# A change to a kernel

A Trainium2 kernel in raw Bass. Each change is traced through the code before it is run; then its result is given, and at the end why.

## The inputs

From the reference program:

~~~python
kernel_name = 'mk_adaln_ffn_d1_seqx_r8_59e4d1'
~~~

The reference program's inputs, by name, type and shape:

~~~text
x: float32 [16, 128, 256]
cond_2048: float32 [16, 256]
L0_cond_ada_w: float32 [256, 1536]
L0_cond_ada_b: float32 [1536]
L0_cond_qkv_w: float32 [256, 6144]
L0_cond_qkv_b: float32 [6144]
L0_cond_out_w: float32 [2048, 256]
L0_cond_out_b: float32 [256]
L0_cond_ffn_w1: float32 [256, 1024]
L0_cond_ffn_b1: float32 [1024]
L0_cond_ffn_w2: float32 [1024, 256]
L0_cond_ffn_b2: float32 [256]
L0_ffn_attn_norm_w: float32 [256]
L0_ffn_q_w: float32 [2048, 256]
L0_ffn_k_w: float32 [512, 256]
L0_ffn_v_w: float32 [512, 256]
L0_ffn_o_w: float32 [256, 2048]
L0_ffn_q_norm_w: float32 [128]
L0_ffn_k_norm_w: float32 [128]
L0_ffn_ffn_norm_w: float32 [256]
L0_ffn_gate_w: float32 [8, 256]
L0_ffn_wg: float32 [8, 176, 256]
L0_ffn_wu: float32 [8, 176, 256]
L0_ffn_wd: float32 [8, 256, 176]
~~~

## The kernel

This version passes the check below. Parts that the changes do not touch are left out, as marked.

~~~python
import concourse.bass as bass
from concourse import mybir
from contextlib import ExitStack
F32 = mybir.dt.float32
F32R = mybir.dt.float32r
BF16 = mybir.dt.bfloat16
ALU = mybir.AluOpType
ACT = mybir.ActivationFunctionType
X = mybir.AxisListType.X
B, T, D = 16, 128, 256
P = 128
KD = D // P
# ... lines 13 to 15 left out
H, DH = 16, 128
HKV = 4
REP = H // HKV
F1 = 1024
NF = F1 // P
E, I = 8, 176
# ... lines 22 to 24 left out
KB = 1024
def program(nc, ins, out):
    ctx = ExitStack()
    with ctx:
        place = {}
        cursor = [16512]
        def sb(name, shape, dtype=F32, at=None):
            size = 4 if dtype in (F32, F32R) else 2
            for n in shape[1:]:
                size *= n
            size = -(-size // 32) * 32
            if at is None:
                at = cursor[0]
                cursor[0] += size
            place[name] = (at, at + size)
            return nc.alloc_sbuf_tensor_at(name, shape, dtype, offset=at)
# ... lines 41 to 49 left out
        ident = sb("ident", [P, P])
# ... lines 51 to 62 left out
        nmax = sb("nmax", [P, 2, GB])
        rsum = sb("rsum", [P, 2, GB])
        rinv = sb("rinv", [P, 2, GB])
        W = cursor[0]
# ... lines 67 to 73 left out
        wo_hi = sb("wo_hi", [P, H, D], F32R, at=W + 96 * KB)
        wo_lo = sb("wo_lo", [P, H, D], F32R, at=W + 112 * KB)
        wo_raw = sb("wo_raw", [P, H, D], at=W + 112 * KB)
        q1 = sb("q1", [P, 2, GT], at=WORK)
        k1 = sb("k1", [P, 2, GT], at=WORK + 4 * KB)
        v1 = sb("v1", [P, 2, GB, 2 * DH], at=WORK + 8 * KB)
        p1 = sb("p1", [P, 2, GB, T], at=WORK + 16 * KB)
        pt1 = sb("pt1", [P, GT], at=WORK + 20 * KB)
        o1_hi = sb("o1_hi", [P, 2, GT], F32R, at=WORK + 22 * KB)
        o1_lo = sb("o1_lo", [P, 2, GT], F32R, at=WORK + 26 * KB)
        ada_w = sb("ada_w", [P, KD, 6 * D], at=W + 16 * KB)
        cond_t = sb("cond_t", [P, KD, B], at=WORK + 30 * KB)
        gb1 = sb("gb1", [P, D], at=WORK + 30 * KB + 512)
        ada_bg = sb("ada_bg", [B, 2, D], at=W + 28 * KB)
        gates = sb("gates", [B, 2, D], at=W + 30 * KB)
        w1_hi = sb("w1_hi", [P, NF, KD, P], F32R, at=W + 16 * KB)
        w1_lo = sb("w1_lo", [P, NF, KD, P], F32R, at=W)
        w1_raw = sb("w1_raw", [P, NF, KD, P], at=W)
        w2_hi = sb("w2_hi", [P, NF, D], F32R, at=W + 24 * KB)
        w2_lo = sb("w2_lo", [P, NF, D], F32R, at=W + 8 * KB)
        w2_raw = sb("w2_raw", [P, NF, D], at=W + 8 * KB)
        gb2 = sb("gb2", [P, D], at=W + 114 * KB)
        hf = sb("hf", [P, 2, GT], at=WORK)
        h_hi = sb("h_hi", [P, 2, GT], F32R, at=WORK + 4 * KB)
        h_lo = sb("h_lo", [P, 2, GT], F32R, at=WORK + 8 * KB)
        wq_hi = sb("wq_hi", [P, KD, H * DH], F32R, at=W + 32 * KB)
        wq_lo = sb("wq_lo", [P, KD, H * DH], F32R, at=W + 48 * KB)
        wq_raw = sb("wq_raw", [P, KD, H * DH], at=W + 48 * KB)
        wkv_hi = sb("wkv_hi", [P, KD, 2 * HKV * DH], F32R, at=W + 64 * KB)
        wkv_lo = sb("wkv_lo", [P, KD, 2 * HKV * DH], F32R, at=W + 72 * KB)
        wkv_raw = sb("wkv_raw", [P, KD, 2 * HKV * DH], at=W + 72 * KB)
        wo2_hi = sb("wo2_hi", [P, H, D], F32R, at=W + 80 * KB)
        wo2_lo = sb("wo2_lo", [P, H, D], F32R, at=W + 96 * KB)
        wo2_raw = sb("wo2_raw", [P, H, D], at=W + 96 * KB)
        W2 = W + 112 * KB
        qr = sb("qr", [P, 2, REP * DH], at=W2)
        rb = sb("rb", [P, REP * DH], at=W2 + 4 * KB)
        sq = sb("sq", [P, REP * DH], at=W2 + 6 * KB)
        kr = sb("kr", [P, HKV * DH], at=W2 + 8 * KB)
        kb = sb("kb", [P, HKV * DH], at=W2 + 10 * KB)
        ksq = sb("ksq", [P, HKV * DH], at=W2 + 12 * KB)
        q_t = sb("q_t", [P, 2, REP * T], at=W2 + 14 * KB)
        k_t = sb("k_t", [P, 2, HKV * T], at=W2 + 18 * KB)
        v_hi = sb("v_hi", [P, 2, HKV * DH], F32R, at=W2 + 22 * KB)
        v_lo = sb("v_lo", [P, 2, HKV * DH], F32R, at=W2 + 26 * KB)
        p2 = sb("p2", [P, 2, REP, T], at=W2 + 30 * KB)
        pt_hi = sb("pt_hi", [P, REP * T], F32R, at=W2 + 34 * KB)
        pt_lo = sb("pt_lo", [P, REP * T], F32R, at=W2 + 36 * KB)
        o2_hi = sb("o2_hi", [P, REP * T], F32R, at=W2 + 38 * KB)
# ... lines 123 to 130 stand in the diff
        q_ve = sb("q_ve", [P, 2, REP], at=small + 32)
        rq = sb("rq", [P, 4, REP], at=small + 64)
        k_ms = sb("k_ms", [P, HKV], at=small + 128)
# ... lines 134 to 139 stand in the diff
        rw = sb("rw", [P, KD, E], at=W + 28 * KB)
        before = sb("before", [P, E, E], at=W + 28 * KB + 256)
        gt = sb("gt", [P, GB, E, E], at=W + 28 * KB + 512)
        eq = sb("eq", [P, GB, E, E], at=W + 29 * KB + 512)
        probs = sb("probs", [P, B, E], at=W2 + 47 * KB)
        pick = sb("pick", [P, GB, E], at=W + 30 * KB + 640)
        r4 = sb("r4", [P, 4, GB], at=W + 30 * KB + 768)
        comb = sb("comb", [P, B, E], at=W + 31 * KB)
        lt = sb("lt", [E, GT], at=place["gate"][0])
        wu_hi = sb("wu_hi", [P, NR, KD, P], F32R, at=W + 32 * KB)
        wu_lo = sb("wu_lo", [P, NR, KD, P], F32R, at=W + 65 * KB)
        wu_raw = sb("wu_raw", [P, NR, KD, P], at=W + 65 * KB)
        wd_hi = sb("wd_hi", [P, NR, D], F32R, at=W + 54 * KB)
        wd_lo = sb("wd_lo", [P, NR, D], F32R, at=W + 43 * KB)
        wd_raw = sb("wd_raw", [P, NR, D], at=W + 43 * KB)
        sg = sb("sg", [P, 2, GT], at=W2)
        em = sb("em", [P, 2, GT], at=W2 + 4 * KB)
        e_hi = sb("e_hi", [P, 2, GT], F32R, at=W2 + 8 * KB)
        e_lo = sb("e_lo", [P, 2, GT], F32R, at=W2 + 12 * KB)
        x0 = sb("x0", [P, GB, D], at=W2 + 16 * KB)
        y = sb("y", [P, GB, D], at=W2 + 20 * KB)
        ct = [sb(f"ct{r}", [E, GT], at=W2 + (42 if r == 0 else 22 + 2 * r) * KB) for r in range(NG)]
        cw = [sb(f"cw{i}", [P, GT], at=W + (76 + 2 * i if i < 2 else 18 + 2 * i if i < 5 else 70 + 2 * i) * KB)
              for i in range(NR)]
        bank = [ctx.enter_context(nc.psum_tensor(f"bank{i}", [P, 512], F32)) for i in range(8)]
        ct_dram = nc.dram_tensor("combination_scratch", (NG, E, GT), F32).ap()
        gates_dram = nc.dram_tensor("gates_scratch", (B, 2, D), F32).ap()
        d_x = [sem(f"d_x{g}") for g in range(NG)]
        d_first, d_small = sem("d_first"), sem("d_small")
        d_ada1, d_ada2 = sem("d_ada1"), sem("d_ada2")
        d_pair = [sem(f"d_pair{c}") for c in range(H // 2)]
        d_gout = sem("d_gout")
        d_gate = sem("d_gate")
        d_wq, d_wkv, d_oproj, d_rope = sem("d_wq"), sem("d_wkv"), sem("d_oproj"), sem("d_rope")
        d_wg, d_wu, d_wd, d_rw, d_xin = sem("d_wg"), sem("d_wu"), sem("d_wd"), sem("d_rw"), sem("d_xin")
        d_w1, d_w2, d_b2 = sem("d_w1"), sem("d_w2"), sem("d_b2")
        d_out = sem("d_out")
        consts, ada_p, ada_s, bq_s = sem("consts"), sem("ada_p"), sem("ada_s"), sem("bq_s")
        w_hi1, w_lo1 = sem("w_hi1"), sem("w_lo1")
        w_lo1p = sem("w_lo1p")
        def lo1(c, i):
            return (w_lo1p, 3 * c + i + 1) if c < 2 else (w_lo1, 3 * (c - 2) + i + 1)
        w_hi2, w_lo2 = sem("w_hi2"), sem("w_lo2")
        n_bn, n_st, n_ve, n_rs, n_xn, n_tp, n_ev = (
            sem(f"n_{x}") for x in ("bn", "st", "ve", "rs", "xn", "tp", "ev"))
        n_m2 = sem("n_m2")
        c_hi, c_lo = sem("c_hi"), sem("c_lo")
        a_qp, a_kp, a_vp, a_sp, a_tp, a_pvp, a_op = (
            sem(f"a_{x}") for x in ("qp", "kp", "vp", "sp", "tp", "pvp", "op"))
        a_q, a_k, a_v, a_mx, a_ex, a_ri, a_pn, a_pt, a_oh, a_ol = (
# ... lines 190 to 193 left out
        w_hi3, w_lo3, g_tab, g_mask = sem("w_hi3"), sem("w_lo3"), sem("g_tab"), sem("g_mask")
        g_kp, g_vp, g_qp, g_tp, g_qtp, g_op, g_pvp, g_ktp, g_sp = (
            sem(f"g_{x}") for x in ("kp", "vp", "qp", "tp", "qtp", "op", "pvp", "ktp", "sp"))
        g_ex, g_ksq, g_sq, g_ph, g_vh, g_qt, g_oh, g_kt = (
            sem(f"g_{x}") for x in ("ex", "ksq", "sq", "ph", "vh", "qt", "oh", "kt"))
        g_x, g_mx, g_nb, g_kb, g_qb, g_ks, g_kr, g_pl, g_ss, g_ri, g_vl, g_ol = (
            sem(f"g_{x}") for x in ("x", "mx", "nb", "kb", "qb", "ks", "kr", "pl", "ss", "ri", "vl", "ol"))
        g_ka, g_rk, g_kv, g_qr, g_rq, g_qv, g_pn = (
            sem(f"g_{x}") for x in ("ka", "rk", "kv", "qr", "rq", "qv", "pn"))
# ... lines 203 to 221 left out
        class Step:
# ... lines 223 to 228 left out
            def live(self, k):
                return self.had(k) and self.u - k < 4 * GB
            def had(self, k):
                return self.u >= k or not self.first
# ... lines 233 to 256 left out
        def span(t, k, g, b0=0, nb=GB):
            return t[:, k, bass.ds((g * GB + b0) * T, nb * T)]
# ... lines 259 to 261 left out
        def _(sp):
# ... lines 263 to 321 left out
            def load_weights(g, i):
                for e, first, end in segments(i):
                    sp.dma_start(cw[i][first:end].unsqueeze(1),
# ... lines 325 to 356 left out
        def _(pool):
            nc.gpsimd.memset(neg_half[:], -0.5).then_inc(consts, 1)
            nc.gpsimd.memset(ident[:], 0.0).then_inc(consts, 1)
            nc.gpsimd.memset(eps[:], EPS).then_inc(consts, 1)
            pool.wait_ge(consts, 3)
            nc.gpsimd.affine_select(out=ident[:], in_=ident[:], compare_op=ALU.not_equal, fill=1.0, base=0,
                                    pattern=[[-1, P]], channel_multiplier=1).then_inc(consts, 1)
            def norm(n, rms=False):
                pool.wait_ge(n_st, n + 1)
                nc.gpsimd.tensor_tensor(vare[:], mv[:, :, 1], eps[:, 0:GB], ALU.add).then_inc(n_ve, 1)
                if rms:
                    nc.gpsimd.tensor_tensor(mean2[:], mv[:, :, 0], mv[:, :, 0], ALU.mult).then_inc(n_m2, 1)
                    pool.wait_ge(n_m2, 2 * (n - 2 * NG) + 1)
                    pool.wait_ge(n_ve, n + 1)
                    nc.gpsimd.tensor_tensor(vare[:], vare[:], mean2[:], ALU.add).then_inc(n_m2, 1)
# ... lines 372 to 379 left out
            def residual_bias(r, g, gb):
                pool.wait_ge(d_gate, 16 * (r + 1))
                for b in range(GB):
                    nc.gpsimd.tensor_tensor(gb[:], gate[:, b], obias[:], ALU.mult).then_inc(r_gb, 1)
                    xs = xres[:, bass.ds(g * GB + b, 1), :].rearrange("p a d -> p (a d)")
                    pool.wait_ge(r_gb, GB * r + b + 1)
                    nc.gpsimd.tensor_tensor(xs, xs, gb[:], ALU.add).then_inc(r_b, 1)
                    if b < GB - 1:
                        pool.wait_ge(r_b, GB * r + b + 1)
            def normalise(n, h):
                pool.wait_ge(a_ri, n + 1)
                nc.gpsimd.tensor_tensor(p1[:, h % 2], p1[:, h % 2],
                                        rinv[:, h % 2].unsqueeze(2).broadcast_to([P, GB, T]),
                                        ALU.mult).then_inc(a_pn, 1)
# ... lines 394 to 412 left out
            nc.gpsimd.memset(mask_f[:], 0.0).then_inc(g_mask, 1)
            pool.wait_ge(g_mask, 1)
            nc.gpsimd.affine_select(out=mask_f[:], in_=mask_f[:], compare_op=ALU.is_ge, fill=-1e30, base=0,
# ... lines 416 to 427 left out
            def step(s):
                n, new_seq = s.n, s.new() and s.kv == 0
                if new_seq:
                    pool.wait_ge(g_kb, s.seq + 1)
                    nc.gpsimd.tensor_tensor(kr[:], kr[:], kb[:], ALU.add).then_inc(g_ka, 1)
                if s.new():
                    pool.wait_ge(g_qb, n + 1)
                    nc.gpsimd.tensor_tensor(qr[:, s.u % 2], qr[:, s.u % 2], rb[:], ALU.add).then_inc(g_qr, 1)
                if s.live(3):
                    pool.wait_ge(g_ri, n - 2)
                    nc.gpsimd.tensor_tensor(p2[:, (s.u - 3) % 2], p2[:, (s.u - 3) % 2],
                                            rinv[:, (s.u - 3) % 2].unsqueeze(2).broadcast_to([P, REP, T]),
                                            ALU.mult).then_inc(g_pn, 1)
                if s.new():
                    pool.wait_ge(g_ss, n + 1)
                    if s.had(2):
                        pool.wait_ge(g_rq, n - 1)
                    nc.gpsimd.tensor_tensor(q_ve[:, s.u % 2], q_ms[:, s.u % 2], eps[:, 0:REP], ALU.add).then_inc(g_qv, 1)
                    pool.wait_ge(g_qv, n + 1)
                    if s.had(4):
                        pool.wait_ge(g_ex, n - 3)
                    nc.gpsimd.tensor_tensor(rq[:, s.u % 4], q_ve[:, s.u % 2], neg_half[:, 0:REP], ALU.pow).then_inc(g_rq, 1)
                if new_seq:
                    pool.wait_ge(g_ks, s.seq + 1)
                    if s.had(4):
                        pool.wait_ge(g_rk, s.seq)
                    nc.gpsimd.tensor_tensor(k_ve[:], k_ms[:], eps[:, 0:HKV], ALU.add).then_inc(g_kv, 1)
# ... lines 455 to 463 left out
        def _(act):
# ... lines 465 to 467 left out
            def router_exp(r):
                act.wait_ge(t_v0, 2 * r + 2)
                of_group = probs[:, bass.ds(r * GB, GB), :]
                nc.scalar.activation(of_group, of_group, ACT.Exp).then_inc(t_ex, 1)
# ... lines 472 to 485 left out
            nc.scalar.activation(bqkv[:, 0], bqkv[:, 0], ACT.Copy, scale=SCALE).then_inc(bq_s, 1)
            split_pair(0)
            def exps(n, h):
# ... lines 489 to 491 left out
                for b in range(GB):
                    last = nc.scalar.activation(p1[:, h % 2, b], bank[3][:, b * T:(b + 1) * T], ACT.Exp,
                                                bias=nmax[:, h % 2, b:b + 1], accum_out=rsum[:, h % 2, b:b + 1])
# ... lines 495 to 501 left out
            def attention1(g, first):
                for h in range(H):
# ... lines 504 to 514 left out
                    nc.scalar.activation(q1[:, h % 2], bank[0][:], ACT.Identity, scale=SCALE,
# ... lines 516 to 562 left out
                for f in range(NF):
                    m = g * NF + f
                    if f == 0 and not first:
                        act.wait_ge(n_ev, 2 * (NG + g + 1))
                        act.wait_ge(f_up, m)
                        cur(NG + g, g)
                    if f == 1 and first:
                        o_hi(n - 1, H - 1)
                    if f >= 1 or not first:
                        h_round(m - 1, (f - 1) % NF, first)
                    act.wait_ge(f_up, m + 1)
                    if f == 0 and first:
                        act.wait_ge(a_sp, n)
                    if f >= 2 or not first:
                        act.wait_ge(f_l, m - 1)
                    nc.scalar.activation(hf[:, f % 2], bank[f % 2][:], ACT.Gelu, bias=b1[:, f:f + 1]).then_inc(f_g, 1)
                    if f == 1 and first:
                        split2(1, 1)
                    if f == 4 and not first:
                        split_out(g - 1)
                    if f == 6:
                        if first:
                            act.wait_ge(a_op, n)
                        split3(g)
            ffn1(0, True)
            with act.Fori(1, NG) as g:
                ffn1(g, False)
            def gate_silu(n, i):
                act.wait_ge(m_gp, n + 1)
                nc.scalar.activation(sg[:, i % 2], bank[i % 2][:], ACT.Silu).then_inc(m_sg, 1)
            def combination_out(r):
                act.wait_ge(t_ctp, r + 1)
                nc.scalar.activation(ct[r][:], bank[4][0:E, :], ACT.Copy).then_inc(t_ct, 1)
                act.wait_ge(t_ct, r + 1)
                act.dma_start(ct_dram[r], ct[r][:]).then_inc(d_ct[r], 16)
            def step(s):
                n, new_seq = s.n, s.new() and s.kv == 0
                if s.u == 0:
                    act.wait_ge(n_ev, 2 * (2 * NG + s.g + 1))
                    if s.first:
                        act.wait_ge(f_up, NG * NF)
                        act.wait_ge(c_lo, KD * 2 * NG)
                    else:
                        act.wait_ge(g_qp, n)
                    cur(2 * NG + s.g, s.g)
                    if s.first:
                        h_round(NG * NF - 1, NF - 1, False)
                if s.live(3):
                    act.wait_ge(g_nb, n - 2)
# ... lines 612 to 618 stand in the diff
                    last.then_inc(g_ex, 1)
                if new_seq:
                    act.wait_ge(g_kb, s.seq + 1)
                    if s.had(4):
                        act.wait_ge(g_ks, s.seq)
                    nc.scalar.activation(ksq[:], bank[1][:], ACT.Square, scale=SCALE).then_inc(g_ksq, 1)
                if s.new():
                    act.wait_ge(g_qb, n + 1)
                    if s.had(1):
                        act.wait_ge(g_ss, n)
                    nc.scalar.activation(sq[:], bank[0][:], ACT.Square, scale=SCALE).then_inc(g_sq, 1)
                if s.u == 13 and not s.first:
                    router_exp(s.g - 1)
                if s.live(5):
                    act.wait_ge(g_pvp, n - 4)
                    if s.had(6):
                        act.wait_ge(g_op, n - 5)
                    nc.scalar.activation(o2_hi[:], bank[6][:], ACT.Copy).then_inc(g_oh, 1)
                if s.live(1):
                    act.wait_ge(g_qtp, n)
                    if s.had(3):
                        act.wait_ge(g_sp, n - 2)
                    nc.scalar.activation(q_t[:, (s.u - 1) % 2], bank[4][:], ACT.Copy).then_inc(g_qt, 1)
                if s.u == 11 and not s.first:
                    logits_copy(s.g - 1, bank[2])
                if s.live(4):
                    act.wait_ge(g_tp, n - 3)
                    if s.had(5):
                        act.wait_ge(g_pvp, n - 4)
                    nc.scalar.activation(pt_hi[:], bank[5][:], ACT.Copy).then_inc(g_ph, 1)
                if new_seq:
                    act.wait_ge(g_vp, s.seq + 1)
                    if s.first and s.u == 0:
                        act.wait_ge(f_dp, NG * NF)
                    if s.had(8):
                        act.wait_ge(g_pvp, 4 * (s.seq - 1))
                    nc.scalar.activation(v_hi[:, s.b % 2], bank[2][:], ACT.Copy).then_inc(g_vh, 1)
                if s.new() and s.kv == 1:
                    act.wait_ge(g_ktp, s.seq + 1)
                    if s.had(8):
                        act.wait_ge(g_sp, 4 * (s.seq - 1))
                    nc.scalar.activation(k_t[:, s.b % 2], bank[1][:], ACT.Copy).then_inc(g_kt, 1)
                if s.first and s.u == 3:
                    split_out(NG - 1)
                if s.first and s.u >= WG_STEP:
                    act.wait_ge(d_wg, 16)
                    nc.scalar.activation(wg_hi[:, s.u - WG_STEP], wg_raw[:, s.u - WG_STEP], ACT.Copy).then_inc(w_hi4, 1)
                if s.u == 4 * GB + 1:
                    act.wait_ge(n_ev, 2 * (3 * NG + 1))
# ... lines 668 to 709 left out
        def _(dve):
# ... lines 711 to 718 left out
            def norm_apply(n, g):
                dve.wait_ge(n_rs, n + 1)
                for b in range(GB):
                    last = nc.vector.tensor_scalar(xn[:, b], xres[:, bass.ds(g * GB + b, 1), :].rearrange("p a d -> p (a d)"),
                                                   mv[:, b, 0:1], rstd[:, b:b + 1], ALU.subtract, ALU.mult)
                last.then_inc(n_xn, 1)
            def norm_apply_rms(n, g):
                dve.wait_ge(n_rs, n + 1)
                for b in range(GB):
                    last = nc.vector.tensor_scalar(xn[:, b], xres[:, bass.ds(g * GB + b, 1), :].rearrange("p a d -> p (a d)"),
                                                   rstd[:, b:b + 1], None, ALU.mult)
                last.then_inc(n_xn, 1)
            def norm_weight(n, g, k, kind, src):
                dve.wait_ge(n_tp, 2 * n + k + 1)
                nc.vector.tensor_scalar(span(act_t, k, g), src[:], norm_w[:, kind, k:k + 1], None,
                                        ALU.mult).then_inc(n_ev, 1)
            def norm_ada(n, g, k, kind, src):
                dve.wait_ge(n_tp, 2 * n + k + 1)
                for b in range(GB):
                    last = nc.vector.tensor_scalar(span(act_t, k, g, b, 1), src[:, b * T:(b + 1) * T],
                                                   ada_t[:, 2 * kind + 1, k, bass.ds(g * GB + b, 1)],
                                                   ada_t[:, 2 * kind, k, bass.ds(g * GB + b, 1)], ALU.mult, ALU.add)
                last.then_inc(n_ev, 1)
            def routing_part(r, part, src=None):
                p = probs[:, bass.ds(r * GB, GB), :]
                wide = [P, GB, E]
                if part == 0:
                    lg = src[:, 0:GB * E].rearrange("p (b e) -> p b e", b=GB)
                    dve.wait_ge(t_ltp, r + 1)
                    nc.vector.tensor_reduce(r4[:, 0], lg, X, ALU.max).then_inc(t_v0, 1)
                    dve.wait_ge(t_v0, 2 * r + 1)
                    nc.vector.tensor_tensor(p, lg, r4[:, 0].unsqueeze(2).broadcast_to(wide), ALU.subtract).then_inc(t_v0, 1)
# ... lines 751 to 757 left out
                if part == 1:
                    dve.wait_ge(t_ex, r + 1)
                    inc(nc.vector.tensor_reduce(r4[:, 1], p, X, ALU.add))
# ... lines 761 to 763 left out
                    inc(nc.vector.tensor_tensor(p, p, r4[:, 2].unsqueeze(2).broadcast_to(wide), ALU.mult))
                    after()
                    pj = p.unsqueeze(2).broadcast_to([P, GB, E, E])
                    pe_ = p.unsqueeze(3).broadcast_to([P, GB, E, E])
                    nc.vector.tensor_tensor(gt[:], pj, pe_, ALU.is_gt)
                    inc(nc.vector.tensor_tensor(eq[:], pj, pe_, ALU.is_equal))
                if part == 2:
                    after()
                    inc(nc.vector.tensor_tensor(eq[:].rearrange("p b e j -> p b (e j)"), eq[:].rearrange("p b e j -> p b (e j)"),
                                                before[:].rearrange("p e j -> p (e j)").unsqueeze(1)
                                                .broadcast_to([P, GB, E * E]), ALU.mult))
                    after()
                    inc(nc.vector.tensor_tensor(gt[:], gt[:], eq[:], ALU.add))
                    after()
                    inc(nc.vector.tensor_reduce(pick[:], gt[:], X, ALU.add))
                if part == 3:
                    picked = comb[:, bass.ds(r * GB, GB), :]
                    after()
                    inc(nc.vector.scalar_tensor_tensor(out=p, in0=pick[:], scalar=2.0, in1=p,
                                                       op0=ALU.is_lt, op1=ALU.mult))
                    after()
                    inc(nc.vector.tensor_reduce(r4[:, 3], p, X, ALU.add))
                    after()
                    inc(nc.vector.tensor_scalar(r4[:, 0], r4[:, 3], 1e-9, None, ALU.add))
# ... lines 788 to 791 left out
                    nc.vector.tensor_tensor(picked, p, r4[:, 1].unsqueeze(2).broadcast_to(wide),
                                            ALU.mult).then_inc(t_cb, 1)
# ... lines 794 to 798 left out
            def residual_scale(r, j):
                dve.wait_ge(r_b, GB * (r + 1))
                nc.vector.tensor_tensor(gate[:, 2 * j:2 * j + 2], bank[6 + j][:].rearrange("p (b d) -> p b d", b=2),
                                        gate[:, 2 * j:2 * j + 2], ALU.mult).then_inc(r_mul, 1)
            def residual_add(r, g):
                for j in range(2):
                    xs = xres[:, bass.ds(g * GB + 2 * j, 2), :]
                    dve.wait_ge(r_mul, 2 * r + j + 1)
                    nc.vector.tensor_tensor(xs, xs, gate[:, 2 * j:2 * j + 2], ALU.add).then_inc(r_x, 1)
            def ada_vectors(chunks):
                for i, c in chunks:
                    for k in range(KD):
                        nc.vector.tensor_scalar(ada_t[:, i, k], bank[7][:, (i * KD + k) * B:(i * KD + k + 1) * B],
                                                ada_bt[:, c * KD + k:c * KD + k + 1], float(i % 2),
                                                ALU.add, ALU.add).then_inc(ada_s, 1)
# ... lines 814 to 828 left out
            def row_max(n, h):
                dve.wait_ge(a_sp, n + 1)
                nc.vector.tensor_reduce(nmax[:, h % 2], bank[3][:].rearrange("p (b s) -> p b s", b=GB), X, ALU.max,
                                        negate=True).then_inc(a_mx, 1)
# ... lines 833 to 840 left out
            def o_lo(n, h):
                dve.wait_ge(a_oh, n + 1)
                nc.vector.scalar_tensor_tensor(out=o1_lo[:, h % 2], in0=bank[5][:], scalar=bqkv[:, 2, h:h + 1],
                                               in1=o1_hi[:, h % 2].bitcast(F32), op0=ALU.add,
                                               op1=ALU.subtract).then_inc(a_ol, 1)
            def attention1(g, first):
                for h in range(H):
# ... lines 848 to 873 left out
                    nc.vector.tensor_scalar(k1[:, h % 2], bank[1][:], bqkv[:, 1, h:h + 1], None, ALU.add).then_inc(a_k, 1)
                    if first and h == 2:
# ... lines 876 to 878 left out
                        nc.vector.tensor_tensor(gates[:], bank[6][0:B, :].rearrange("b (c d) -> b c d", c=2), ada_bg[:],
                                                ALU.add).then_inc(ada_s, 1)
# ... lines 881 to 919 left out
            split2(0, 1)
            p_t(n - 1)
            split2(1, 0)
            o_lo(n - 1, H - 1)
            def h_rest(m, f, first):
                dve.wait_ge(f_h, m + 1)
                if f >= 2 or not first:
                    dve.wait_ge(f_dp, m - 1)
                elif f == 0:
                    dve.wait_ge(a_pvp, n - 2)
                nc.vector.tensor_tensor(h_lo[:, f % 2], hf[:, f % 2], h_hi[:, f % 2].bitcast(F32),
                                        ALU.subtract).then_inc(f_l, 1)
            def ffn1(g, first):
                done = NG - 1 if first else g - 1
                for f in range(NF):
                    m = g * NF + f
                    if f == 0 and not first:
                        cur_rest(NG + g, g)
                    if f == 4:
                        dve.wait_ge(n_bn, 2 * NG + g)
                    if f == 2:
                        if first:
                            dve.wait_ge(a_op, n)
                        else:
                            dve.wait_ge(f_dp, m - 2)
                        residual_scale(NG + g - 1, 0)
                        residual_scale(NG + g - 1, 1)
                    if f >= 1 or not first:
                        h_rest(m - 1, (f - 1) % NF, first)
                    if f == 1 and first:
                        split2(1, 1)
                    if f == 2:
                        residual_add(NG + g - 1, done)
                        dve.wait_ge(r_x, 2 * (NG + g))
                    if f == 4:
                        norm_sums()
                        if not first:
                            split_out(g - 1)
                    if f == 3:
                        norm_stats(done)
                    if f == 5 and first:
                        norm_apply(2 * NG - 1, done)
                    if f == 5 and not first:
                        norm_apply_rms(2 * NG + g - 1, done)
                    if f == 6:
                        split3(g)
                        if first:
                            dve.wait_ge(d_rope, 32)
                            for i in range(4):
                                nc.vector.scalar_tensor_tensor(out=rope[:, i], in0=rope[:, i], scalar=SCALE if i < 2 else 1.0,
# ... lines 970 to 978 stand in the diff
                                norm_ada(2 * NG - 1, done, k, 1, bank[2 + k])
                            else:
                                norm_weight(2 * NG + g - 1, done, k, 0, bank[2 + k])
# ... lines 982 to 988 stand in the diff
                    dve.wait_ge(sem_, value)
                nc.vector.tensor_tensor(out_cos.rearrange("p (h d) -> p h d", d=DH), heads,
                                        rope[:, table].unsqueeze(1).broadcast_to([P, 4, DH]), ALU.mult)
                for sem_, value in sin_free:
                    dve.wait_ge(sem_, value)
                nc.vector.tensor_tensor(out_sin.rearrange("p (h c d) -> p h c d", c=2, d=DH // 2),
                                        src.rearrange("p (h c d) -> p h c d", c=2, d=DH // 2)[:, :, ::-1, :],
                                        rope[:, table + 1].rearrange("p (c d) -> p c d", c=2).unsqueeze(1)
                                        .broadcast_to([P, 4, 2, DH // 2]), ALU.mult).then_inc(done, 1)
            def step(s):
                n, new_seq, prev = s.n, s.new() and s.kv == 0, 3 * NG + s.g - 1
                done = NG - 1 if s.first else s.g - 1
                if s.u == 0:
                    cur_rest(2 * NG + s.g, s.g)
                if s.first and s.u == 0:
                    dve.wait_ge(r_b, GB * 2 * NG)
                    h_rest(NG * NF - 1, NF - 1, False)
                if s.first and s.u == 2:
                    dve.wait_ge(f_dp, NG * NF)
                    residual_scale(2 * NG - 1, 0)
                    residual_scale(2 * NG - 1, 1)
                if s.first and s.u == 5:
                    residual_add(2 * NG - 1, NG - 1)
                if s.first and s.u == 14:
                    dve.wait_ge(m_sel, 2)
                if s.u == 7:
                    if s.first:
                        dve.wait_ge(r_x, 4 * NG)
# ... lines 1017 to 1028 stand in the diff
                if new_seq:
                    free = [(g_ktp, s.seq)] if s.had(4) else []
                    rotate(kr[:], kb[:], bank[1][:], 2, [(g_kp, s.seq + 1)] + free, free, g_kb)
                if s.u == 7:
                    dve.wait_ge(n_bn, prev + 1)
                if s.new() and s.kv == 1:
                    dve.wait_ge(g_rk, s.seq + 1)
                    dve.wait_ge(g_ka, s.seq + 1)
                    kh = kr[:].rearrange("p (h d) -> p h d", d=DH)
                    nc.vector.tensor_tensor(kh, kh, rk[:].unsqueeze(2).broadcast_to([P, HKV, DH]),
                                            ALU.mult).then_inc(g_kr, 1)
                if s.u == 12 and not s.first:
                    routing_part(s.g - 1, 0, bank[2])
                if s.new():
                    rotate(qr[:, s.u % 2], rb[:], bank[0][:], 0,
                           [(g_qp, n + 1)] + ([(g_qtp, n - 1)] if s.had(2) else []),
                           [(g_qr, n)] if s.had(1) else [], g_qb)
                if s.live(3):
                    dve.wait_ge(g_ex, n - 2)
                    nc.vector.reciprocal(rinv[:, (s.u - 3) % 2], rsum[:, (s.u - 3) % 2]).then_inc(g_ri, 1)
                if s.u == 7:
                    norm_sums()
                if new_seq:
                    dve.wait_ge(g_ksq, s.seq + 1)
                    nc.vector.tensor_reduce(k_ms[:], ksq[:].rearrange("p (h d) -> p h d", d=DH), X,
                                            ALU.add).then_inc(g_ks, 1)
                if s.new():
                    dve.wait_ge(g_sq, n + 1)
                    if s.had(2):
                        dve.wait_ge(g_rq, n - 1)
                    nc.vector.tensor_reduce(q_ms[:, s.u % 2], sq[:].rearrange("p (h d) -> p h d", d=DH), X,
                                            ALU.add).then_inc(g_ss, 1)
                if s.live(5):
                    dve.wait_ge(g_oh, n - 4)
                    nc.vector.tensor_tensor(o2_lo[:], bank[6][:], o2_hi[:].bitcast(F32), ALU.subtract).then_inc(g_ol, 1)
                if s.kv == 1 and s.had(9):
                    dve.wait_ge(g_op, 4 * (s.seq - 1))
                    xs = xres[:, bass.ds(s.seq - 2, 1), :].rearrange("p a d -> p (a d)")
                    nc.vector.tensor_tensor(xs, xs, bank[7][:, 0:D], ALU.add).then_inc(g_x, 1)
                if s.live(4):
                    dve.wait_ge(g_ph, n - 3)
                    nc.vector.tensor_tensor(pt_lo[:], bank[5][:], pt_hi[:].bitcast(F32), ALU.subtract).then_inc(g_pl, 1)
                if new_seq:
                    dve.wait_ge(g_vh, s.seq + 1)
                    nc.vector.tensor_tensor(v_lo[:, s.b % 2], bank[2][:], v_hi[:, s.b % 2].bitcast(F32),
                                            ALU.subtract).then_inc(g_vl, 1)
                if s.u == 9:
                    norm_apply_rms(prev, done)
                if s.u == 10:
                    for k in range(KD):
# ... lines 1079 to 1104 left out
            def experts(g, first):
                last_norm = 4 * NG - 1
                for i in range(NR):
# ... lines 1108 to 1115 left out
                    nc.vector.tensor_tensor(sg[:, i % 2], sg[:, i % 2], bank[2 + i % 2][:], ALU.mult).then_inc(m_su, 1)
# ... lines 1117 to 1122 left out
                    nc.vector.tensor_tensor(em[:, i % 2], sg[:, i % 2], cw[i][:], ALU.mult).then_inc(m_em, 1)
# ... lines 1124 to 1143 left out
            def result(g):
# ... lines 1145 to 1147 left out
                for j in range(2):
                    nc.vector.tensor_tensor(y[:, 2 * j:2 * j + 2], bank[6 + j][:].rearrange("p (b d) -> p b d", b=2),
                                            xres[:, bass.ds(g * GB + 2 * j, 2), :], ALU.add).then_inc(m_y, 1)
            def result_input(g):
                dve.wait_ge(d_xin, 16 * (g + 1))
                dve.wait_ge(m_y, 4 * g + 2)
                for j in range(2):
                    nc.vector.tensor_tensor(y[:, 2 * j:2 * j + 2], y[:, 2 * j:2 * j + 2], x0[:, 2 * j:2 * j + 2],
                                            ALU.add).then_inc(m_y, 1)
# ... lines 1157 to 1163 left out
        def _(pe):
            def norm_transposes(n, k, dst):
                for b in range(GB):
                    last = pe.transpose(dst[:, b * T:(b + 1) * T], xn[:, b, k * P:(k + 1) * P], ident[:])
# ... lines 1168 to 1202 left out
            def p_transposes(n, h):
# ... lines 1204 to 1206 left out
                for b in range(GB):
                    last = pe.transpose(bank[4][:, b * T:(b + 1) * T], p1[:, h % 2, b], ident[:])
# ... lines 1209 to 1219 left out
            def down(banks, lhs_hi, lhs_lo, rhs_hi, rhs_lo, first, last_one):
                for b in range(GB):
                    bs = slice(b * T, (b + 1) * T)
                    for i, (l, r) in enumerate(split_products(lhs_hi[:, bs], lhs_lo[:, bs], rhs_hi, rhs_lo)):
                        last = pe.matmul(bank[banks[b // 2]][:, b % 2 * D:b % 2 * D + D], l, r,
                                         start=(first and b % 2 == 0 and i == 0), stop=(last_one and i == 2),
                                         skip_group_check=True)
# ... lines 1227 to 1365 left out
            def router_transposes(r, dst):
                for b in range(GB):
                    last = pe.transpose(dst[:, b * E:(b + 1) * E], lt[:, b * T:(b + 1) * T], ident[0:E, 0:E])
                last.then_inc(t_ltp, 1)
            def combination_transposes(g):
                pe.wait_ge(t_cb, g + 1)
                for b in range(GB):
                    last = pe.transpose(bank[4][0:E, b * T:(b + 1) * T], comb[:, g * GB + b, :], ident[:])
# ... lines 1374 to 1386 left out
            def step(s):
                n, new_seq = s.n, s.new() and s.kv == 0
                def keys_queries():
                    if new_seq:
                        if s.had(4):
# ... lines 1392 to 1396 left out
                    if s.new():
                        if s.had(1):
# ... lines 1399 to 1402 left out
                        token_product(bank[0][:], s.b, wq_hi, wq_lo,
                                      slice(s.kv * REP * DH, (s.kv + 1) * REP * DH)).then_inc(g_qp, 1)
                    if s.u == 12 and not s.first:
                        router_transposes(s.g - 1, bank[2])
                def output_product():
# ... lines 1408 to 1413 left out
                    if kv == 0 and s.had(10):
                        pe.wait_ge(g_x, s.seq - 1)
                    for j in range(REP):
                        js = slice(j * T, (j + 1) * T)
                        for i, (l, r) in enumerate(split_products(o2_hi[:, js], o2_lo[:, js],
                                                                  wo2_hi[:, kv * REP + j], wo2_lo[:, kv * REP + j])):
                            last = pe.matmul(bank[7][:, 0:D], l, r, start=(kv == 0 and j == 0 and i == 0),
                                             stop=(kv == HKV - 1 and j == REP - 1 and i == 2))
                    last.then_inc(g_op, 1)
                def values():
                    if not new_seq:
                        return
                    if s.had(4):
# ... lines 1427 to 1430 left out
                def weighted_values():
# ... lines 1432 to 1436 left out
                    if s.had(6):
# ... lines 1438 to 1445 left out
                    output_product()
                    weighted_values()
                    keys_queries()
                    values()
                else:
                    if s.u == 0:
                        ffn_down(NG * NF - 2, NF - 2)
                        pe.wait_ge(w_lo3, 8)
                        pe.wait_ge(f_g, NG * NF)
                        pe.wait_ge(n_ev, 2 * (3 * NG - 1))
                    keys_queries()
                    output_product()
                    if s.u == 12:
                        weighted_values()
                        values()
                    else:
                        values()
                        if s.first and s.u == 0:
                            ffn_down(NG * NF - 1, NF - 1)
                        weighted_values()
                if s.u == 11 and not s.first:
                    router_product(s.g - 1, bank[2])
                if s.live(1):
                    pe.wait_ge(g_qr, n)
                    if s.had(2):
                        pe.wait_ge(g_qt, n - 1)
                    for j in range(REP):
                        last = pe.transpose(bank[4][:, j * T:(j + 1) * T],
                                            qr[:, (s.u - 1) % 2, j * DH:(j + 1) * DH], ident[:])
                    last.then_inc(g_qtp, 1)
                if s.live(4):
                    pe.wait_ge(g_pn, n - 3)
                    if s.had(5):
                        pe.wait_ge(g_pl, n - 4)
                    for j in range(REP):
                        last = pe.transpose(bank[5][:, j * T:(j + 1) * T], p2[:, (s.u - 4) % 2, j], ident[:])
                    last.then_inc(g_tp, 1)
                if s.new() and s.kv == 1:
                    pe.wait_ge(g_kr, s.seq + 1)
                    for j in range(HKV):
                        last = pe.transpose(bank[1][:, j * T:(j + 1) * T], kr[:, j * DH:(j + 1) * DH], ident[:])
                    last.then_inc(g_ktp, 1)
                if s.u == 10:
                    pe.wait_ge(n_xn, 3 * NG + s.g)
                    pe.wait_ge(g_kt, s.g * GB + 3)
                    pe.wait_ge(g_vl, s.g * GB + 3)
                    for k in range(KD):
                        norm_transposes(3 * NG + s.g - 1, k, bank[1 + k])
                if s.live(2):
                    kv, slot = (s.u - 2) % HKV, (s.u - 2) // HKV % 2
# ... lines 1496 to 1507 stand in the diff
                    combination_transposes(0)
                    pe.wait_ge(w_lo4, NR)
                    pe.wait_ge(g_qb, NG * 4 * GB)
                    pe.wait_ge(g_sq, NG * 4 * GB)
                    inner_product(0, 0, 0, True, 3 * NG)
                if s.u == 4 * GB + 3:
                    pe.wait_ge(g_vl, B)
                    inner_product(0, 0, 1, True)
                if s.u == 4 * GB + 4:
                    pe.wait_ge(g_kt, B)
                    inner_product(0, 1, 0, True)
                if s.u == 4 * GB + 5:
                    pe.wait_ge(g_ex, NG * 4 * GB)
                    inner_product(0, 1, 1, True)
            attention2(pe, step)
            def expert_down(n, i):
                pe.wait_ge(m_l, n + 1)
                down((6, 7), e_hi[:, i % 2], e_lo[:, i % 2], wd_hi[:, i], wd_lo[:, i], i == 0, i == NR - 1).then_inc(m_dp, 1)
            def experts(g, first):
                for i in range(NR):
                    n = g * NR + i
                    if i == 0:
                        if first:
                            pe.wait_ge(g_pl, NG * 4 * GB)
                            pe.wait_ge(g_ol, NG * 4 * GB)
                            pe.wait_ge(g_x, B)
                        else:
                            expert_down(n - 2, NR - 2)
                    if i >= 2 or not first:
                        inner_product(g, i, 0, first, 3 * NG + g if i == 0 else None)
                        inner_product(g, i, 1, first)
                    if first and i >= 2 and (i - 2) % 4 == 0:
                        pe.wait_ge(w_lo4, NR + 3 + (i - 2) // 4 + 1)
                    if i == 3 and not first:
                        pe.wait_ge(m_y, 4 * g - 2)
                        expert_down(n - 3, 0)
                    if i >= (2 if first else 3) or (i == 1 and not first):
                        expert_down(n - 2, (i - 2) % NR)
                    if first and i in (5, 8, 10):
                        r = (5, 8, 10).index(i) + 1
                        pe.wait_ge(t_ct, r)
                        combination_transposes(r)
                    if first and i in (3, 4):
                        if i == 3:
                            pe.wait_ge(n_xn, 4 * NG)
                        else:
                            pe.wait_ge(n_ev, 2 * 4 * NG - 1)
                        norm_transposes(4 * NG - 1, i - 3, bank[5])
                    if first and i == 5:
                        router_product(NG - 1, bank[5])
# ... lines 1558 to 1567 left out
def layout(a):
# ... lines 1569 to 1577 left out
    return {
# ... lines 1579 to 1582 left out
        "ada_bg": np.broadcast_to(a["L0_cond_ada_b"].reshape(6, D)[[2, 5]], (B, 2, D)),
# ... lines 1584 to 1617 left out
~~~

## The check

Each version is built for the chip and then run in the instruction-level simulator with its race detector on. The run must end, and the outputs must be finite and agree with the reference within bounds. A version can fail by a data race, a semaphore race, a deadlock, NaN or inf, wrong values, a read of memory that it has not written, or a refusal by the build. The simulator fills memory that was never written with NaN and refuses most reads of bytes that still belong to an earlier tile.

## Change 1, to the kernel above

~~~diff
--- before.py
+++ after.py
@@ -123,8 +123,7 @@
         o2_lo = sb("o2_lo", [P, REP * T], F32R, at=W2 + 40 * KB)
         rope = sb("rope", [P, 4, DH], at=W2 + 42 * KB)
         cos_sin = sb("cos_sin", [P, 2, DH], at=W2 + 44 * KB)
-        mask = sb("mask", [P, REP * T], BF16, at=W2 + 45 * KB)
-        ident_b = sb("ident_b", [P, P], BF16, at=W2 + 46 * KB)
+        sm = sb("sm", [P, 2, REP, T], at=W + 22 * KB)
         mask_f = sb("mask_f", [P, T], at=W2 + 46 * KB + 256)
         small = W2 + 46 * KB + 768
         q_ms = sb("q_ms", [P, 2, REP], at=small)
@@ -134,6 +133,7 @@
         k_ve = sb("k_ve", [P, HKV], at=small + 160)
         rk = sb("rk", [P, HKV], at=small + 192)
         nb = sb("nb", [P, 2, REP], at=small + 224)
+        nrq = sb("nrq", [P, REP], at=W + 26 * KB)
         wg_hi = sb("wg_hi", [P, NR, KD, P], F32R, at=W)
         wg_lo = sb("wg_lo", [P, NR, KD, P], F32R, at=W + 11 * KB)
         wg_raw = sb("wg_raw", [P, NR, KD, P], at=W + 11 * KB)
@@ -612,7 +612,7 @@
                     if s.had(5):
                         act.wait_ge(g_tp, n - 4)
                     for j in range(REP):
-                        last = nc.scalar.activation(p2[:, (s.u - 3) % 2, j], bank[3][:, j * T:(j + 1) * T], ACT.Exp,
+                        last = nc.scalar.activation(p2[:, (s.u - 3) % 2, j], sm[:, (s.u - 3) % 2, j], ACT.Exp,
                                                     scale=rq[:, (s.u - 3) % 4, j:j + 1],
                                                     bias=nb[:, (s.u - 3) % 2, j:j + 1],
                                                     accum_out=rsum[:, (s.u - 3) % 2, j:j + 1])
@@ -970,9 +970,6 @@
                                                                in1=cos_sin[:, i % 2], op0=ALU.mult,
                                                                op1=ALU.mult).then_inc(g_tab, 1)
                             dve.wait_ge(g_mask, 2)
-                            nc.vector.tensor_copy(mask[:].rearrange("p (j s) -> p j s", j=REP),
-                                                  mask_f[:].unsqueeze(1).broadcast_to([P, REP, T])).then_inc(g_tab, 1)
-                            nc.vector.tensor_copy(ident_b[:], ident[:]).then_inc(g_tab, 1)
                     if f == 7:
                         for k in range(KD):
                             if first:
@@ -982,7 +979,7 @@
             ffn1(0, True)
             with dve.Fori(1, NG) as g:
                 ffn1(g, False)
-            dve.wait_ge(g_tab, 6)
+            dve.wait_ge(g_tab, 4)
             def rotate(out_cos, out_sin, src, table, cos_free, sin_free, done):
                 heads = src.rearrange("p (h d) -> p h d", d=DH)
                 for sem_, value in cos_free:
@@ -1017,12 +1014,19 @@
                     else:
                         dve.wait_ge(g_x, GB * s.g)
                 if s.live(3):
+                    if s.had(5):
+                        dve.wait_ge(g_ex, n - 4)
+                    dve.wait_ge(g_rq, n - 2)
+                    nc.vector.tensor_copy(nrq[:], rq[:, (s.u - 3) % 4])
                     dve.wait_ge(g_sp, n - 2)
-                    nc.vector.tensor_reduce(nmax[:, (s.u - 3) % 2], bank[3][:].rearrange("p (j s) -> p j s", j=REP), X,
-                                            ALU.max, negate=True).then_inc(g_mx, 1)
-                    dve.wait_ge(g_rq, n - 2)
+                    nc.vector.tensor_scalar(nrq[:], nrq[:], -1.0, None, ALU.mult)
+                    for j in range(REP):
+                        last = nc.vector.tensor_tensor_reduce(
+                            out=sm[:, (s.u - 3) % 2, j], in0=bank[3][:, j * T:(j + 1) * T], in1=mask_f[:], scale=1.0,
+                            scalar=-3.0e38, op0=ALU.add, op1=ALU.max, accum_out=nmax[:, (s.u - 3) % 2, j:j + 1])
+                    last.then_inc(g_mx, 1)
                     dve.wait_ge(g_mx, n - 2)
-                    nc.vector.tensor_tensor(nb[:, (s.u - 3) % 2], nmax[:, (s.u - 3) % 2], rq[:, (s.u - 3) % 4],
+                    nc.vector.tensor_tensor(nb[:, (s.u - 3) % 2], nmax[:, (s.u - 3) % 2], nrq[:],
                                             ALU.mult).then_inc(g_nb, 1)
                 if s.u == 7:
                     norm_stats(done)
@@ -1496,12 +1500,11 @@
                     pe.wait_ge(g_qt, n - 1)
                     pe.wait_ge(g_kt, s.g * GB + (s.u - 2) // HKV + 1)
                     if s.had(3):
-                        pe.wait_ge(g_ex, n - 2)
-                    pe.matmul(bank[3][:], ident_b[:], mask[:], start=True, stop=False, skip_group_check=True)
+                        pe.wait_ge(g_mx, n - 2)
                     for j in range(REP):
                         js = slice(j * T, (j + 1) * T)
                         last = pe.matmul(bank[3][:, js], q_t[:, s.u % 2, js], k_t[:, slot, kv * T:(kv + 1) * T],
-                                         start=False, stop=(j == REP - 1), skip_group_check=True)
+                                         start=True, stop=True)
                     last.then_inc(g_sp, 1)
                 if s.u == 4 * GB + 2:
                     pe.wait_ge(g_qt, NG * 4 * GB)
~~~

### Trace

1. Hunks in order.
 - SBUF names: `mask` (W2+45 KB) and `ident_b` (W2+46 KB) go; `sm` [P,2,4,128] fp32 appears at W+22 KB.
 - `nrq` [P,4] fp32 appears at W+26 KB.
 - ACT exp reads `sm[:, (s.u - 3) % 2, j]` instead of `bank[3]`.
 - DVE `ffn1`: two copies with `g_tab` increments go.
 - `dve.wait_ge(g_tab, 6)` becomes 4.
 - DVE `step`: new waits on `g_ex` and `g_rq`, a copy to `nrq`, an in-place negation, four `tensor_tensor_reduce` into `sm` and `nmax`, and `nb` computed from `nrq`.
 - PE: the mask matmul goes, the `g_ex` wait becomes `g_mx`, and the score matmuls take `start=True, stop=True`.

2. Place of `sm` and `nrq`. `sm` takes 2*4*128*4 = 4096 bytes, W+22 to W+26 KB; `nrq` takes 16 bytes, padded to 32, at W+26 KB. The last earlier tenants are `w1_hi` (W+16 to W+24 KB) and `w2_hi` (W+24 to W+32 KB). Could the FFN still read them? The first `sm` write is at u=3 of the first group. DVE at u=2 executes `dve.wait_ge(f_dp, NG * NF)`, which follows the last down product, and that product consumes results of the last up product. Both tenants are finished. `wg_lo` starts at W+11 KB; its pitch to W+22 KB leaves it clear, with `wg_hi` in the 11 KB before it. `rw` begins at W+28 KB.

3. Later tenants: `cw[i]` for i=2,3,4 sits at W+22, W+24 and W+26 KB. Their loads need `ct_dram`. The first `combination_transposes(0)` is at `s.u == 4 * GB + 2`, u=18, which is also the last step with `live(3)` (18-3 = 15 < 16). The copy `ct[0]` on ACT follows, and its DMA is sent after `t_ct`. The place of `combination_out(0)` within the ACT step and the waits of the loads are left out, so this overlap stays undecided by printed lines; nothing printed shows a conflict.

4. Semaphore `g_tab`. The rope loop runs i=0..3 with one increment each, 4 in total; formerly two copies brought 6. The wait of 4 is met. `dve.wait_ge(g_mask, 2)` remains, so `mask_f` (512 bytes, W2+46 KB+256) is complete before DVE reads it. It ends exactly where `small` starts.

5. PE and bank 3. Four matmuls write 128 columns each with `start=True`. The Trainium skill's PSUM page says the clear affects written-bits over the whole bank, not data; no later matmul accumulates on a slice, so the four results survive. At u=2 there is no `had(3)` wait. At u=3, n=3, the wait is `g_mx >= 1`. The first `g_mx` increment is on the fourth reduction of DVE step 3, after all four reads of bank 3. DVE step 3 needs `g_sp >= 1`, which PE step 2 gave. There is no cycle. Bank 3 is no longer read by ACT here, so `g_mx` covers its only consumer.

6. Slot reuse of `sm`. At n=5, slot 0 was last written at n=3 and read by the first exp. The new wait is `g_ex >= n-4 = 1`, which is that exp. At n=6, `g_ex >= 2` covers slot 1; a middle step n=20 waits for 16, the exp of step 18. The same wait covers `nb`, `nmax` parity 0 and 1. ACT step 3 reads `sm` after `act.wait_ge(g_nb, n - 2)`; `g_nb` comes from the product issued after the DVE wait on `g_mx`, so writer and reader are ordered. This closes.

7. Arithmetic. Formerly `nmax` was minus the maximum times `rq`. Now `nmax` is the maximum and `nrq` is meant to be minus `rq`, so `nb` has the same sign. Masked scores near -1e30 exceed the initial -3.0e38 and give exponent zero. Each row has its diagonal unmasked. `in0` is in PSUM and `in1` in SBUF, so there is only one PSUM input. All outputs are fp32 in SBUF.

8. `rq` read. `dve.wait_ge(g_rq, n - 2)` at n=3 is 1, the pow for unit 0. Slot reuse on Pool waits on `g_ex` n-3, whose exp follows `g_nb` and therefore the copy. Closed.

9. The `nrq` chain on DVE. The lines are:
 `nc.vector.tensor_copy(nrq[:], rq[:, (s.u - 3) % 4])`
 `dve.wait_ge(g_sp, n - 2)`
 `nc.vector.tensor_scalar(nrq[:], nrq[:], -1.0, None, ALU.mult)`
 Does anything order the copy's write before the second instruction's read? The copy carries no `then_inc`. The wait between is on `g_sp`, incremented by PE. At n=3 it needs 1, given in PE step 2, with no dependence on this copy; it may be met already. At n=20 it needs 18, from PE step 19, whose gate is `g_mx >= 17`, raised in the previous DVE step. Again it does not cover the copy.

10. Does the DVE queue itself supply that order? The Trainium skill's VectorE page states that the drain does not make a same-engine read-after-write safe, and that a semaphore or one intervening DVE op removes the stale read it measured. A wait is a sequencer matter and is not an intervening DVE op. The kernel itself treats such pairs this way: `dve.wait_ge(g_mx, n - 2)` stands between the DVE write of `nmax` and its DVE read, and `routing_part` puts `after()` between dependent ops. So the pair on `nrq` is unordered in every trip, from n=3 onward. The detector has the same 16 bytes per partition written and read without an edge.

11. The second link, negation to `nb`: four reductions lie between, the last raises `g_mx`, and DVE waits for it. `norm_apply` likewise increments only on the last of several instructions. This link closes. The next step's copy overwriting `nrq` comes after this step's `dve.wait_ge(g_ex, n - 2)`, and that exp waited for `g_nb`, which the product reading `nrq` raises.

12. Weighing. Bank 3, `sm`, `g_tab` and the mask are accounted for; the `cw` overlap is undecided but later. The copy-then-negate on `nrq` has no completion edge on any schedule and is met at the first `live(3)` step. The forecast is a data race reported on `nrq`.

Verdict before the run: it fails with a data race (chance of passing: 8 in 100).

### Result

The version failed with a data race.

~~~text
RaceCondition: Single-core race (core 0)
READ(nrq_138) without proper synchronization with prior op WRITE(nrq_138) which is DVE instruction #662, but this READ is only synchronized with DVE instructions through #660.
Prior Instruction I-4159 : DVE TensorCopy wait:S[g_rq]>=1 out=[dt.float32@nrq_138_set:[[4, 128], [1, 4]]] in=[dt.float32@rq_133_set:[[16, 128], [1, 4]]] 
Current Instruction I-4161 : DVE TensorScalarPtr wait:S[g_sp]>=1 out=[dt.float32@nrq_138_set:[[4, 128], [1, 4]]] in=[dt.float32@nrq_138_set:[[4, 128], [1, 4]], -1] op0=AluOpType.mult reverse0=False op1=AluOpType.bypass reverse1=False apply_transpose=False is_tensor_scalar_addr=False is_scalar_tensor_tensor=False is_tensor_tensor_scan=False negate_second_output=False 
~~~

## Trying a fix

Steps 9 and 10 found this. I-4159, DVE #662, is the `tensor_copy` into `nrq`; I-4161 is the negation reading it, synchronised only through #660. Its `g_sp` wait does not cover #662. Negating straight from `rq` removes the pair.

~~~diff
--- before.py
+++ after.py
@@ -1018,7 +1018,6 @@
                         dve.wait_ge(g_ex, n - 4)
                     dve.wait_ge(g_rq, n - 2)
-                    nc.vector.tensor_copy(nrq[:], rq[:, (s.u - 3) % 4])
+                    nc.vector.tensor_scalar(nrq[:], rq[:, (s.u - 3) % 4], -1.0, None, ALU.mult)
                     dve.wait_ge(g_sp, n - 2)
-                    nc.vector.tensor_scalar(nrq[:], nrq[:], -1.0, None, ALU.mult)
                     for j in range(REP):
                         last = nc.vector.tensor_tensor_reduce(
~~~

`nrq` now has one write per step, from `rq` after the `g_rq` wait. Its reader, the product into `nb`, waits for `g_mx`, which the last reduction raises after that write. No count or place changes. The remaining risks lie in what the first fault hid: the behaviour of `tensor_tensor_reduce`, and the places of `sm` and `nrq` under `cw`, whose loads are left out. The printed order favours a pass. Chance of passing: 83 in 100.

The patched version passed the check.

The run confirms that the patch cures the fault: `nrq` gets minus `rq` in one instruction, so no DVE instruction reads the intermediate value. Nothing of the change is given up, and no wait is added. An increment on the copy with a wait for it before the negation would also serve. The passing run found no fault in `tensor_tensor_reduce` or in the `cw` overlap; the patched version was not run on a chip.

## Why change 1 failed

The deciding rule comes from the Trainium skill's VectorE page: queue order and the per-op drain do not make a same-engine read-after-write safe. Before the change there was no `nrq`: the product into `nb` read `rq` after `dve.wait_ge(g_rq, n - 2)`.

A chip could read stale values: that page measured stale reads between consecutive DVE ops on trn2.

The trace in hindsight. Steps 9 and 10 decided it, and they hold: the copy lacks an increment, and `g_sp` belongs to PE.

Step 1 calls the DVE wait on `g_rq` new; the diff only moves it up, and the wait on `g_ex` alone is new.

Step 7 words one value wrongly: in the removed lines `nmax` was minus the maximum, and it was `nb` that was this times `rq`; the sign it derives for `nb` stands. Step 7's "Each row has its diagonal unmasked" rests on a left-out line, the pattern of the `mask_f` select.

Step 3 left the `cw` overlap with `sm` and `nrq` undecided because the ordering lines are left out; the patched version keeps those addresses, and the check found no fault there. Its pass likewise supports the `sm` slots, `g_tab` at 4 and the bank 3 reuse in the simulator.

To carry over. When a change adds a DVE instruction that reads what the DVE instruction just before it wrote, look for a wait on a semaphore that the writer raises, directly or through a later DVE op; a wait on another engine's unrelated progress does not order the pair.
